# A change to a kernel

A Trainium2 kernel in Tile for eight cores. Each change is traced through the code before it is run; then its result is given, and at the end why.

## The inputs

From the reference program:

~~~python
kernel_name = 'mk_recurrent_d1_jaxref_r8_56355d'
~~~

The reference program's inputs, by name, type and shape, before any split over the cores:

~~~text
L0_attn_x: bfloat16 [4, 1024, 256]
L0_attn_w_q: bfloat16 [256, 256]
L0_attn_w_k: bfloat16 [256, 64]
L0_attn_w_v: bfloat16 [256, 64]
L0_attn_w_o: bfloat16 [256, 256]
L0_attn_attn_norm_w: bfloat16 [256]
L0_attn_moe_norm_w: bfloat16 [256]
L0_attn_gate_w: bfloat16 [256, 8]
L0_attn_w1: bfloat16 [8, 256, 128]
L0_attn_w3: bfloat16 [8, 256, 128]
L0_attn_w2: bfloat16 [8, 128, 256]
L0_ffn_gate_w: bfloat16 [704, 256]
L0_ffn_up_w: bfloat16 [704, 256]
L0_ffn_down_w: bfloat16 [256, 704]
L0_ffn_gate_s: bfloat16 [704]
L0_ffn_up_s: bfloat16 [704]
L0_ffn_down_s: bfloat16 [256]
~~~

## The kernel

This version passes the check below.

~~~python
from contextlib import ExitStack
import numpy as np
import concourse.bass as bass
import concourse.tile as tile
from concourse import mybir
from concourse.masks import make_identity
F32 = mybir.dt.float32
BF = mybir.dt.bfloat16
FP = mybir.dt.float16
FR = mybir.dt.float32r
AF = mybir.ActivationFunctionType
ALU = mybir.AluOpType
AX = mybir.AxisListType
ET = mybir.EngineType
EPS = 1e-5
NEG = -30000.0
def input_shard_spec():
    return {}
def _tables():
    half = 8
    inv = 1.0 / (10000.0 ** (np.arange(half, dtype=np.float64) / half))
    part = np.arange(128)
    a, i64 = part % 2, part // 2
    par = np.stack([a, 1 - a])
    posk = 128 * np.arange(8)[None, None, :] + (2 * i64 + par)[:, :, None]
    posq = 256 * np.arange(4)[None, None, :] + 2 * part[None, :, None] + np.arange(2)[:, None, None]
    def cs(pos, scale):
        ang = pos[..., None].astype(np.float32) * inv.astype(np.float32)
        c, s = np.cos(ang.astype(np.float64)) * scale, np.sin(ang.astype(np.float64)) * scale
        cc = np.repeat(c, 2, axis=-1)
        ss = np.stack([-s, s], axis=-1).reshape(cc.shape)
        return cc, ss
    kc, ks = cs(posk, 1.0)
    qc, qs = cs(posq, 0.25)
    mrow = -1.5 * np.sqrt(np.log(1.0 + posq))
    mask = np.where((2 * i64 + par)[:, :, None] > 2 * np.arange(64)[None, None, :] + np.arange(2)[:, None, None], NEG, 0.0)
    tab = np.concatenate([kc.reshape(2, 128, 128), ks.reshape(2, 128, 128), qc.reshape(2, 128, 64), qs.reshape(2, 128, 64), mrow, mask], 2)
    return tab.astype(np.float32)
def _tables_full():
    inv = (1.0 / (10000.0 ** (np.arange(8, dtype=np.float64) / 8))).astype(np.float32)
    ang = np.arange(1024, dtype=np.float32)[:, None] * inv[None, :]
    c, s = np.cos(ang.astype(np.float64)), np.sin(ang.astype(np.float64))
    rope = np.concatenate([np.repeat(c, 2, axis=-1), np.stack([-s, s], axis=-1).reshape(1024, 16)], 1)
    mask = np.where(np.arange(-1024, 1024)[None, :] > np.arange(128)[:, None], -1e30, 0.0)
    return rope.astype(np.float32), mask.astype(np.float32)
def kernel(tc, ins, outs):
    nc = tc.nc
    out = outs[0]
    V, S, G, PE = nc.vector, nc.scalar, nc.gpsimd, nc.tensor
    tab_d = nc.inline_tensor(_tables(), name="tabs")
    rope_np, fmask_np = _tables_full()
    rope_d = nc.inline_tensor(rope_np, name="rope_full")
    fmask_d = nc.inline_tensor(fmask_np, name="mask_full")
    x = ins["L0_attn_x"]
    with (
        tc.sbuf_pool(name="cst", bufs=1) as cst,
        tc.sbuf_pool(name="wk", bufs=2) as wk,
        tc.psum_pool(name="pss", bufs=2) as pss,
        tc.psum_pool(name="pso", bufs=1) as pso,
        tc.psum_pool(name="psm", bufs=3) as psm,
    ):
        wq = cst.tile([128, 2, 384], BF, name="wq")
        S.dma_start(out=wq[:, :, 256:320], in_=ins["L0_attn_w_k"].rearrange("(c d) n -> d c n", d=128))
        S.dma_start(out=wq[:, :, 320:384], in_=ins["L0_attn_w_v"].rearrange("(c d) n -> d c n", d=128))
        S.dma_start(out=wq[:, :, 0:256], in_=ins["L0_attn_w_q"].rearrange("(c d) n -> d c n", d=128))
        nwT = cst.tile([128, 2, 2], BF, name="nwT")
        S.dma_start(out=nwT[:, 0], in_=ins["L0_attn_attn_norm_w"][:].rearrange("(c d) -> d c", d=128))
        pid = nc.sync.partition_id()
        p_sp = pid % 2
        xb = x[bass.ds(pid // 2, 1), :, :].rearrange("b (j i p) d -> i (b j) p d", i=128, p=2)
        xs = cst.tile([128, 2, 4, 256], BF, name="xs")
        tab = cst.tile([128, 452], F32, name="tab_s")
        for j0, j1 in ((0, 1), (1, 4)):
            for a in range(2):
                nc.sync.dma_start(out=xs[:, a, j0:j1], in_=xb[:, j0:j1, bass.ds(p_sp if a == 0 else 1 - p_sp, 1), :].rearrange("i j a d -> i j (a d)"))
        nc.sync.dma_start(out=tab[:], in_=tab_d[bass.ds(p_sp, 1), :, :].rearrange("a p f -> (a p) f"))
        tabk_c = tab[:, 0:128].rearrange("p (b f) -> p b f", b=8)
        tabk_s = tab[:, 128:256].rearrange("p (b f t) -> p b f t", b=8, t=2)
        maskf = tab[:, 388:452]
        sc_b = cst.tile([128, 2, 6], BF, name="sc_b")
        dsB = cst.tile([128, 256], BF, name="dsB")
        nc.sync.dma_start(out=dsB[:], in_=ins["L0_ffn_down_s"][:].partition_broadcast(128))
        for n, nm in enumerate(("L0_ffn_gate_s", "L0_ffn_up_s")):
            nc.sync.dma_start(out=sc_b[:, n, 0:5], in_=ins[nm][0:640].rearrange("(k p) -> p k", p=128))
            nc.sync.dma_start(out=sc_b[:, n, 5:6], in_=ins[nm][576:704].rearrange("(k p) -> p k", p=128))
        gT = cst.tile([128, 2, 2, 704], BF, name="gT")
        dT = cst.tile([128, 6, 256], BF, name="dT")
        for n, nm in enumerate(("L0_ffn_gate_w", "L0_ffn_up_w")):
            for c in range(2):
                nc.sync.dma_start_transpose(gT[:, n, c, :], ins[nm][:, c * 128:(c + 1) * 128])
        for k in range(6):
            i0 = min(128 * k, 576)
            nc.sync.dma_start_transpose(dT[:, k, :], ins["L0_ffn_down_w"][:, i0:i0 + 128])
        wo = cst.tile([128, 2, 256], BF, name="wo")
        nc.sync.dma_start(out=wo[:], in_=ins["L0_attn_w_o"].rearrange("(c d) n -> d c n", d=128))
        gw = cst.tile([128, 2, 8], BF, name="gw")
        nc.sync.dma_start(out=gw[:], in_=ins["L0_attn_gate_w"].rearrange("(c d) n -> d c n", d=128))
        nc.sync.dma_start(out=nwT[:, 1], in_=ins["L0_attn_moe_norm_w"][:].rearrange("(c d) -> d c", d=128))
        w1 = cst.tile([128, 2, 8, 128], BF, name="w1")
        w3 = cst.tile([128, 2, 8, 128], BF, name="w3")
        w2 = cst.tile([128, 8, 256], BF, name="w2")
        for c in range(2):
            nc.sync.dma_start(out=w1[:, c], in_=ins["L0_attn_w1"][:, c * 128:(c + 1) * 128, :].rearrange("e d i -> d e i"))
            nc.sync.dma_start(out=w3[:, c], in_=ins["L0_attn_w3"][:, c * 128:(c + 1) * 128, :].rearrange("e d i -> d e i"))
        nc.sync.dma_start(out=w2[:], in_=ins["L0_attn_w2"].rearrange("e i d -> i e d"))
        epsb = cst.tile([128, 2], F32, name="epsb")
        V.memset(epsb[:, 0:1], EPS)
        V.memset(epsb[:, 1:2], EPS * EPS)
        dum = cst.tile([128, 2], F32, name="dum")
        S.activation(dum[:, 0:1], epsb[:, 0:1], AF.Sqrt)
        mhalf = cst.tile([128, 1], F32, name="mhalf")
        G.memset(mhalf[:], -0.5)
        identf = cst.tile([128, 128], F32, name="identf")
        make_identity(nc, identf[:])
        identh = cst.tile([128, 128], FP, name="identh")
        G.tensor_copy(identh[:], identf[:])
        ident = cst.tile([128, 128], BF, name="ident")
        G.tensor_copy(ident[:], identf[:])
        zero = cst.tile([128, 512], BF, name="zero")
        V.memset(zero[:], 0.0)
        Kp = cst.tile([128, 8, 4, 64], FP, name="Kp")
        V.memset(Kp[:, :, :, 48:64].bitcast(mybir.dt.uint16), 0x3C00)
        Qp = cst.tile([128, 4, 16, 64], FP, name="Qp")
        G.memset(Qp[:, :, :, 48:64], 0.0)
        Va = cst.tile([128, 8, 4, 32], FP, name="Va")
        G.memset(Va[:, :, :, 17:32], 0.0)
        G.memset(Va[:, :, :, 16:17], 1.0)
        wr = cst.tile([128, 2, 384], FR, name="wr")
        S.copy(wr[:, :, 256:384], wq[:, :, 256:384])
        for c in range(2):
            for gp in range(2):
                S.copy(wr[:, c, 128 * gp:128 * gp + 128].rearrange("p (r g f) -> p r g f", r=4, g=2),
                       wq[:, c, 128 * gp:128 * gp + 128].rearrange("p (g r f) -> p r g f", r=4, g=2))
        nwf = cst.tile([128, 2, 2], F32, name="nwf")
        V.tensor_copy(nwf[:, 0], nwT[:, 0])
        xnT = cst.tile([128, 2, 4, 128, 2], FR, name="xnT")
        xoT = cst.tile([128, 2, 4, 128], FP, name="xoT")
        xno = cst.tile([128, 4, 256], FP, name="xno")
        KT = [cst.tile([128, 2, 8, 128], FP, name=f"KT{gg}") for gg in range(2)]
        for gg in range(2):
            G.memset(KT[gg][64 - 64 * gg:128 - 64 * gg], 0.0)
        QT = cst.tile([128, 2, 4, 4, 128], FP, name="QT")
        gff = cst.tile([128, 4, 256], BF, name="gff")
        hd = cst.tile([128, 6, 512], BF, name="hd")
        maskb = cst.tile([128, 64], BF, name="maskb")
        keep = cst.tile([128, 64], BF, name="keep")
        scf = cst.tile([128, 2, 6], F32, name="scf")
        sch = cst.tile([128, 6], F32, name="sch")
        scp = cst.tile([128, 6], F32, name="scp")
        mine = [cst.tile([128, 256], BF, name=f"mine{j}") for j in range(4)]
        rzs = cst.tile([128, 4, 16], F32, name="rzs")
        okm = cst.tile([128, 16], BF, name="okm")
        G.memset(okm[:], 0.0)
        oks = cst.tile([128, 8, 16], BF, name="oks")
        ones = cst.tile([128, 1], BF, name="ones")
        G.memset(ones[:], 1.0)
        every = [cst.tile([128, 8, 256], BF, name=f"every{j}") for j in range(4)]
        lnst = {}
        def stats(t0, t1):
            n = t1 - t0
            st = cst.tile([128, 2, n, 6], F32, name=f"st{t0}")
            mv = cst.tile([128, 2, n, 2], F32, name=f"mv{t0}")
            for u in range(n):
                for a in range(2):
                    V.bn_stats(st[:, a, u], xs[:, a, t0 + u])
                    V.bn_aggr(mv[:, a, u], st[:, a, u])
            sd = cst.tile([128, 3, n], F32, name=f"sd{t0}")
            rr = cst.tile([128, 3, n], F32, name=f"rr{t0}")
            nb = cst.tile([128, n], F32, name=f"nb{t0}")
            def finish():
                if t0 < 2:
                    S.activation(sd[:, 0:2], mv[:, :, :, 1], AF.Sqrt, bias=epsb[:, 1:2], scale=1.0 + EPS)
                    S.activation(sd[:, 2], mv[:, 0, :, 1], AF.Sqrt, bias=epsb[:, 0:1])
                    if t0 == 1:
                        S.activation(dum[:, 1:2], sd[:, 0, 0:1], AF.Exp)
                    yield
                    V.reciprocal(rr[:], sd[:])
                else:
                    G.tensor_scalar(sd[:, 0:2], mv[:, :, :, 1], 1.0 + EPS, EPS * EPS, ALU.mult, ALU.add)
                    G.tensor_scalar(sd[:, 2], mv[:, 0, :, 1], EPS, 0.0, ALU.add, ALU.add)
                    G.tensor_tensor(rr[:], sd[:], mhalf[:].unsqueeze(2).to_broadcast([128, 3, n]), ALU.pow)
                    yield
                for u in range(n):
                    V.tensor_scalar(nb[:, u:u + 1], mv[:, 0, u, 0:1], rr[:, 2, u:u + 1], -1.0, ALU.mult, ALU.mult)
                    lnst[t0 + u] = (mv[:, :, u], rr[:, :, u], nb[:, u:u + 1])
                yield
            return finish()
        def center(j):
            mv, rr, nb = lnst[j]
            xc = wk.tile([128, 2, 256], F32, name="xc")
            for a in range(2):
                V.tensor_scalar(xc[:, a], xs[:, a, j], mv[:, a, 0:1], rr[:, a:a + 1], ALU.subtract, ALU.mult)
            return xc
        heavy = [False]
        def prep(j, xc, pre=False):
            for _ in (0,):
                pTs = []
                big = pss.tile([128, 2, 512], F32, name="sp") if pre else None
                for c in range(2):
                    pT = big[:, c, 0:256].rearrange("p (a i) -> p a i", a=2) if pre else psm.tile([128, 2, 128], F32, name="pT", tag="m")
                    for a in range(2):
                        PE.transpose(pT[:, a], xc[:, a, c * 128:(c + 1) * 128], identf[:])
                    pTs.append(pT)
                yield
                if j == 2:
                    yield
                    yield
                for c in range(2):
                    S.activation(xnT[:, c, j].rearrange("p i a -> p a i"), pTs[c][:] if not pre else pTs[c], AF.Copy, scale=nwf[:, 0, c:c + 1])
                yield
            b0 = 2 * j
            pk = psm.tile([128, 2, 128], F32, name="pk", tag="m")
            for hh in range(2):
                for c in range(2):
                    PE.matmul(pk[:, hh], xnT[:, c, j, 64 * hh:64 * hh + 64].rearrange("p i a -> p (i a)"), wr[:, c, 256:384], start=c == 0, stop=c == 1)
            pq = psm.tile([128, 256], F32, name="pq", tag="m")
            for c in range(2):
                PE.matmul(pq[:], xnT[:, c, j, :, 0], wr[:, c, 0:256], start=c == 0, stop=c == 1)
            yield
            heavy[0] = not pre
            k1 = wk.tile([128, 2, 4, 16], F32, name="k1")
            k2 = wk.tile([128, 2, 4, 8, 2], F32, name="k2")
            k3 = wk.tile([128, 2, 4, 16], F32, name="k3")
            kv = pk[:, :, 0:64].rearrange("p h (g f t) -> p h g f t", g=4, t=2)
            kp = Kp[:, b0:b0 + 2].rearrange("p b g s -> p (b g) s")
            k3v = k3[:].rearrange("p h g f -> p (h g) f")
            qc = tab[:, 256 + 16 * j:272 + 16 * j]
            qs = tab[:, 320 + 16 * j:336 + 16 * j].rearrange("p (f t) -> p f t", t=2)
            qv = pq[:].rearrange("p (h f t) -> p h f t", h=16, t=2)
            q1 = wk.tile([128, 16, 16], F32, name="q1")
            q2 = wk.tile([128, 16, 8, 2], F32, name="q2")
            q3 = wk.tile([128, 16, 16], F32, name="q3")
            l1 = wk.tile([128, 16], F32, name="l1")
            qp = Qp[:, j]
            def kcos():
                V.tensor_tensor(k1[:], pk[:, :, 0:64].rearrange("p h (g f) -> p h g f", g=4),
                                tabk_c[:, b0:b0 + 2].unsqueeze(2).to_broadcast([128, 2, 4, 16]), ALU.mult)
            def ksin(t):
                V.tensor_tensor(k2[:, :, :, :, t], kv[:, :, :, :, 1 - t],
                                tabk_s[:, b0:b0 + 2, :, t].unsqueeze(2).to_broadcast([128, 2, 4, 8]), ALU.mult)
            def ksum():
                V.tensor_tensor(k3[:], k1[:], k2[:].rearrange("p h g f t -> p h g (f t)"), ALU.add)
                G.tensor_copy(kp[:, :, 0:16], k3v)
            def khi():
                V.tensor_copy(kp[:, :, 32:48], k3v)
            def klo():
                V.tensor_tensor(kp[:, :, 16:32], k3v, kp[:, :, 32:48], ALU.subtract)
            def vals():
                (S.copy if j == 0 else V.tensor_copy)(Va[:, b0:b0 + 2, :, 0:16], pk[:, :, 64:128].rearrange("p h (g f) -> p h g f", g=4))
            def qcos():
                V.tensor_tensor(q1[:], pq[:].rearrange("p (h f) -> p h f", h=16), qc.unsqueeze(1).to_broadcast([128, 16, 16]), ALU.mult)
            def qsin(t):
                V.tensor_tensor(q2[:, :, :, t], qv[:, :, :, 1 - t], qs[:, :, t].unsqueeze(1).to_broadcast([128, 16, 8]), ALU.mult)
            def qsum():
                (G if j == 3 else V).tensor_tensor(q3[:], q1[:], q2[:].rearrange("p h f t -> p h (f t)"), ALU.add)
                (S.copy if pre else G.tensor_copy)(qp[:, :, 0:32].rearrange("p h (u f) -> p h u f", u=2), q3[:].unsqueeze(2).to_broadcast([128, 16, 2, 16]))
            def ql1():
                V.tensor_reduce(l1[:], q3[:], axis=AX.X, op=ALU.add, apply_absolute_value=True)
            def qmax():
                V.tensor_scalar(qp[:, :, 48], l1[:], tab[:, 384 + j:385 + j], None, ALU.mult)
            def qlo():
                (G if j == 3 else V).tensor_tensor(qp[:, :, 32:48], q3[:], qp[:, :, 0:16], ALU.subtract)
            def ktrans():
                if j == 0:
                    pkt = pss.tile([128, 2, 1024], FP, name="sp0", tag="sp")[:, 0, 0:512].rearrange("p (g h i) -> p g h i", g=2, h=2)
                else:
                    pkt = psm.tile([128, 2, 2, 128], FP, name="pkt", tag="m")[:]
                for hh in range(2):
                    for gp in range(2):
                        PE.transpose(pkt[:, gp, hh], Kp[:, b0 + hh, 2 * gp:2 * gp + 2].rearrange("p g s -> p (g s)"), identh[:])
                yield
                for gg in range(2):
                    (S.copy if j == 0 else V.tensor_copy)(KT[gg][64 * gg:64 * gg + 64, :, b0:b0 + 2, :], pkt[64 * gg:64 * gg + 64])
                yield
            def qtrans():
                pqt = psm.tile([128, 2, 4, 128], FP, name="pqt", tag="m")
                for gp in range(2):
                    for r in range(4):
                        PE.transpose(pqt[:, gp, r], Qp[:, j, 8 * gp + 2 * r:8 * gp + 2 * r + 2].rearrange("p g s -> p (g s)"), identh[:])
                yield
                if j == 0:
                    V.tensor_copy(QT[:, 0, j], pqt[:, 0])
                    S.copy(QT[:, 1, j], pqt[:, 1])
                else:
                    V.tensor_copy(QT[:, :, j], pqt[:])
                yield
            if j == 1:
                qcos(), qsin(0), qsin(1)
                yield
                qsum(), kcos(), ql1(), ksin(0), qmax(), ksin(1), qlo(), ksum(), vals(), khi(), klo()
                yield
                yield from qtrans()
                yield from ktrans()
                return
            kcos(), ksin(0), ksin(1), qcos(), ksum(), qsin(0), khi(), qsin(1), klo(), qsum(), vals()
            if not pre:
                yield
                yield
            ql1(), qmax(), qlo()
            heavy[0] = False
            yield
            yield from ktrans()
            yield from qtrans()
        def own(j):
            mv, rr, nb = lnst[j]
            if j == 0:
                S.activation(xno[:, j], xs[:, 0, j], AF.Identity, bias=nb, scale=rr[:, 2:3])
            else:
                V.tensor_scalar(xno[:, j], xs[:, 0, j], mv[:, 0, 0:1], rr[:, 2:3], ALU.subtract, ALU.mult)
        def ownT(jj):
            pX = psm.tile([128, 2, 2, 128], FP, name="pX", tag="m")
            for u in range(2):
                for c in range(2):
                    PE.transpose(pX[:, c, u], xno[:, 2 * jj + u, c * 128:(c + 1) * 128], identh[:])
            yield
            S.copy(xoT[:, :, 2 * jj:2 * jj + 2], pX[:])
            yield
        def ffn_scales():
            G.tensor_copy(nwf[:, 1], nwT[:, 1])
            G.tensor_copy(scf[:], sc_b[:])
            G.tensor_scalar(sch[:], scf[:, 0], 0.5, 0.0, ALU.mult, ALU.add)
            G.tensor_tensor(scp[:], sch[:], scf[:, 1], ALU.mult)
            G.memset(scp[0:64, 5:6], 0.0)
            G.tensor_scalar(dsB[:], dsB[:], 0.5, 0.0, ALU.mult, ALU.add)
        def ffn_scale_down(k):
            G.tensor_tensor(dT[:, k], dT[:, k], dsB[:], ALU.mult)
        early = [False]
        def ffn_hidden(k):
            i0 = min(128 * k, 576)
            pg = psm.tile([128, 512], F32, name="pg", tag="m")
            for c in range(2):
                PE.matmul(pg[:], gT[:, 0, c, i0:i0 + 128], xoT[:, c].rearrange("p j i -> p (j i)"), start=c == 0, stop=c == 1)
            yield
            th = wk.tile([128, 512], BF, name="thf")
            S.activation(th[:], pg[:], AF.Tanh, scale=sch[:, k:k + 1])
            sg = wk.tile([128, 512], BF, name="sg")
            V.scalar_tensor_tensor(sg[:], th[:], 1.0, pg[:], ALU.add, ALU.mult)
            early[0] = False
            yield
            pu = psm.tile([128, 512], F32, name="pu", tag="m")
            for c in range(2):
                PE.matmul(pu[:], gT[:, 1, c, i0:i0 + 128], xoT[:, c].rearrange("p j i -> p (j i)"), start=c == 0, stop=c == 1)
            yield
            V.scalar_tensor_tensor(hd[:, k, :], pu[:], scp[:, k:k + 1], sg[:], ALU.mult, ALU.mult)
            early[0] = k < 5
            yield
        def ffn_out(j):
            py = psm.tile([128, 256], F32, name="py", tag="m")
            for k in range(6):
                PE.matmul(py[:], hd[:, k, j * 128:(j + 1) * 128], dT[:, k], start=k == 0, stop=k == 5)
            yield
            th = wk.tile([128, 256], BF, name="thg")
            S.activation(th[:], py[:], AF.Tanh)
            V.scalar_tensor_tensor(gff[:, j], th[:], 1.0, py[:], ALU.add, ALU.mult)
            yield
        units = [(j, b, gp) for j in range(4) for b in range(2 * j + 2) for gp in range(2)]
        sps, Os, aos = {}, {}, {}
        def geom(n):
            j, b, gp = units[n]
            lo = 64 if b == 2 * j + 1 else 0
            return j, b, gp, lo, 128 - lo
        def masked_later(j, b):
            return (j, b) in ((2, 4), (2, 5), (3, 6))
        def scores(n):
            if n >= len(units):
                return
            j, b, gp, lo, w = geom(n)
            sp = sps[n] if n in sps else pss.tile([128, 2, 512], F32, name="sp")
            diag = b >= 2 * j and not masked_later(j, b)
            for gg in range(2):
                PE.matmul(sp[:, gg, 0:4 * w], KT[gg][:, gp, b, :], QT[:, gp, j, :, lo:128], start=True, stop=not diag)
            if diag:
                for gg in range(2):
                    PE.matmul(sp[:, gg, 0:4 * w].rearrange("p (r q) -> p r q", r=4)[:, :, 0:64], ident[:],
                              maskb[:].unsqueeze(1).to_broadcast([128, 4, 64]), start=False, stop=True)
            sps[n] = sp
        def expo(n):
            j, b, gp, lo, w = geom(n)
            pt = wk.tile([128, 2, 512], BF, name="pt", bufs=4)
            S.activation(pt[:, :, 0:4 * w], sps.pop(n)[:, :, 0:4 * w], AF.Exp)
            return pt
        def causal(n, pt):
            j, b, gp, lo, w = geom(n)
            if masked_later(j, b):
                pv4 = pt[:, :, 0:4 * w].rearrange("p g (r q) -> p g r q", r=4)[:, :, :, 0:64]
                V.tensor_tensor(pv4, pv4, keep[:].unsqueeze(1).unsqueeze(1).to_broadcast([128, 2, 4, 64]), ALU.mult)
        def pv(n, pts):
            j, b, gp, lo, w = geom(n)
            if b == 0:
                Os[j] = pso.tile([128, 4, 128], F32, name="O")
            for g in range(4):
                PE.matmul(Os[j][32 * g:32 * g + 32, :, lo:128], Va[:, b, g, :], pts[g // 2][:, g % 2, 0:4 * w].rearrange("p (r q) -> p r q", r=4),
                          start=b == 0, stop=b == 2 * j + 1, tile_position=(0, 32 * g))
        def finalize(j):
            ot = wk.tile([128, 4, 128], F32, name="ot")
            S.copy(ot[:], Os[j][:])
            aos[j] = ot
        def gap():
            yield
            yield
        def post(j, narrow=False, tail=False):
            yield from post_tile(None, xno[:, j], gff[:, j], xs[:, 0, j], mine[j][:], j, narrow, tail)
        def post_tile(ao, xn, gf, xr, dst, j=None, narrow=False, tail=False):
            if tail:
                both0 = pss.tile([128, 2, 512], F32, name="sp")
            def fill(n):
                if tail:
                    for i in range(n):
                        PE.matmul(both0[:, i % 2, :], zero[:, 0:128], zero[:], start=True, stop=True)
            fill(2)
            if ao is None:
                pao = psm.tile([128, 4, 4, 32], F32, name="pao", tag="m")
                for r in range(4):
                    PE.transpose(pao[:, r].rearrange("p g f -> p (g f)"), aos[j][:, r], identf[:])
                fill(3)
                yield
                rz = rzs[:, j].rearrange("p (a b) -> p a b", a=4)
                V.reciprocal(rz, pao[:, :, :, 16])
                ao = wk.tile([128, 16, 16], FP, name="ao")
                V.tensor_tensor(ao[:].rearrange("p (g r) f -> p r g f", g=4), pao[:, :, :, 0:16], rz.unsqueeze(3).to_broadcast([128, 4, 4, 16]), ALU.mult)
                yield
            pat = psm.tile([128, 2, 128], FP, name="pat", tag="m")
            for c in range(2):
                PE.transpose(pat[:, c], ao[:].rearrange("p h f -> p (h f)")[:, c * 128:(c + 1) * 128], identh[:])
            fill(2)
            yield
            aoT = wk.tile([128, 2, 128], FP, name="aoT")
            V.tensor_copy(aoT[:], pat[:])
            yield
            po = psm.tile([128, 256], F32, name="po", tag="m")
            for c in range(2):
                PE.matmul(po[:], aoT[:, c], wo[:, c], start=c == 0, stop=c == 1)
            fill(9)
            yield
            s1 = wk.tile([128, 256], F32, name="s1")
            V.tensor_tensor(s1[:], po[:], xn, ALU.add)
            if tail:
                clip = wk.tile([128, 64], F32, name="clip")
                V.tensor_scalar(clip[:], rzs[:].rearrange("p a b -> p (a b)"), 1e-30, 1e30, ALU.max, ALU.min)
                V.tensor_tensor(clip[:], clip[:], rzs[:].rearrange("p a b -> p (a b)"), ALU.is_equal)
                V.tensor_reduce(okm[:, 0:1], clip[:], axis=AX.X, op=ALU.min)
            if j in (1, 2):
                yield
                yield
            sq = wk.tile([128, 256], BF, name="sq")
            ss = wk.tile([128, 1], F32, name="ss")
            S.activation(sq[:], s1[:], AF.Square, accum_out=ss[:])
            yield
            yield
            rstd = wk.tile([128, 1], F32, name="rstd")
            ms = wk.tile([128, 1], F32, name="ms")
            V.tensor_scalar(ms[:], ss[:], 1.0 / 256, EPS, ALU.mult, ALU.add)
            G.tensor_tensor(rstd[:], ms[:], mhalf[:], ALU.pow)
            hm = wk.tile([128, 256], FP, name="hm")
            V.tensor_scalar(hm[:], s1[:], rstd[:], None, ALU.mult)
            if tail:
                send_flag()
            base = wk.tile([128, 256], F32, name="base")
            def make_base():
                G.tensor_tensor(base[:], s1[:], gf, ALU.mult)
                G.tensor_tensor(base[:], base[:], xr, ALU.add)
            if tail:
                make_base()
            yield
            pht = psm.tile([128, 2, 128], FP, name="pht", tag="m")
            for c in range(2):
                PE.transpose(pht[:, c], hm[:, c * 128:(c + 1) * 128], identh[:])
            yield
            hmT = wk.tile([128, 2, 128], FP, name="hmT")
            for c in range(2):
                V.tensor_scalar(hmT[:, c], pht[:, c], nwf[:, 1, c:c + 1], None, ALU.mult)
            yield
            hT = wk.tile([128, 8, 128], BF, name="hT")
            cw = wk.tile([128, 8], BF, name="cw")
            def proj(w, hh, dst):
                for e4 in range(4):
                    for c in range(2):
                        PE.matmul(dst[:, e4], w[:, c, hh * 4 + e4], hmT[:, c], start=c == 0, stop=c == 1)
            def gu(hh):
                pg = psm.tile([128, 4, 128], F32, name="pg2", tag="m")
                pu = psm.tile([128, 4, 128], F32, name="pu2", tag="m")
                proj(w1, hh, pg)
                proj(w3, hh, pu)
                return pg, pu
            def silu(pg):
                sg = wk.tile([128, 4, 128], BF, name="sg2")
                if tail:
                    S.activation(sg[:], pg[:], AF.Silu)
                else:
                    th2 = wk.tile([128, 4, 128], BF, name="th2")
                    S.activation(th2[:], pg[:], AF.Tanh, scale=0.5)
                    V.scalar_tensor_tensor(sg[:], th2[:], 1.0, pg[:], ALU.add, ALU.mult)
                return sg
            def mul(sg, pu):
                su = wk.tile([128, 4, 128], BF, name="su2")
                V.tensor_tensor(su[:], pu[:], sg[:], ALU.mult)
                return su
            def act(pg, pu):
                return mul(silu(pg), pu)
            def cmat(hh):
                pc = psm.tile([128, 4, 128], F32, name="pc2", tag="m")
                for e4 in range(4):
                    e = hh * 4 + e4
                    PE.matmul(pc[:, e4], cw[:, e:e + 1].to_broadcast([128, 128]), ident[:], start=True, stop=True)
                return pc
            pl = psm.tile([128, 8], F32, name="pl", tag="m")
            for c in range(2):
                PE.matmul(pl[:], hmT[:, c], gw[:, c], start=c == 0, stop=c == 1)
            if tail:
                pg0 = both0[:, 0].rearrange("p (e t) -> p e t", e=4)
                pu0 = pss.tile([128, 2, 512], F32, name="sp")[:, 0].rearrange("p (e t) -> p e t", e=4)
                pg1 = psm.tile([128, 4, 128], F32, name="pg2", tag="m")
                proj(w1, 0, pg0)
                proj(w3, 0, pu0)
                proj(w1, 1, pg1)
            elif not narrow:
                gu0 = gu(0)
            yield
            lg = wk.tile([128, 8], F32, name="lg")
            V.tensor_copy(lg[:], pl[:])
            mx = wk.tile([128, 8], F32, name="mx")
            V.max(mx[:], lg[:])
            nb_ = wk.tile([128, 1], F32, name="nb_")
            V.tensor_scalar(nb_[:], mx[:, 0:1], mx[:, 1:2], -0.5, ALU.add, ALU.mult)
            ge = wk.tile([128, 8], F32, name="ge")
            V.tensor_scalar(ge[:], lg[:], mx[:, 1:2], 0.5 if tail else 0.25, ALU.is_ge, ALU.mult)
            th = wk.tile([128, 8], F32, name="th")
            def weights():
                S.activation(th[:], lg[:], AF.Tanh, bias=nb_[:])
                V.scalar_tensor_tensor(cw[:], th[:], 1.0, ge[:], ALU.add, ALU.mult)
            if narrow:
                yield
                gu0 = gu(0)
                yield
                weights()
            if tail:
                sg0 = silu(pg0)
                weights()
                pc0 = cmat(0)
                pu1 = psm.tile([128, 4, 128], F32, name="pu2", tag="m")
                proj(w3, 1, pu1)
                sg1 = silu(pg1)
                su0 = mul(sg0, pu0)
                V.tensor_tensor(hT[:, 0:4], pc0[:], su0[:], ALU.mult)
                pc1 = cmat(1)
                pcs = wk.tile([128, 4, 128], BF, name="pcs")
                S.copy(pcs[:], pc1[:])
                su1 = mul(sg1, pu1)
                V.tensor_tensor(hT[:, 4:8], pcs[:], su1[:], ALU.mult)
            else:
                su0 = act(*gu0)
                yield
                gu1 = gu(1)
                yield
                if not narrow:
                    weights()
                su1 = act(*gu1)
                yield
                pc = [cmat(hh) for hh in range(2)]
                yield
                for hh, su in enumerate((su0, su1)):
                    V.tensor_tensor(hT[:, 4 * hh:4 * hh + 4], pc[hh][:], su[:], ALU.mult)
                make_base()
            yield
            py = psm.tile([128, 256], F32, name="py2", tag="m")
            for e in range(8):
                PE.matmul(py[:], hT[:, e], w2[:, e], start=e == 0, stop=e == 7)
            yield
            s2 = wk.tile([128, 256], F32, name="s2")
            V.tensor_tensor(s2[:], py[:], gf, ALU.mult)
            (V if tail else G).tensor_tensor(dst, s2[:], base[:], ALU.add)
            yield
        with ExitStack() as es:
            es.enter_context(tc.manual_schedule(engines={ET.PE, ET.Activation, ET.DVE, ET.Pool}))
            def chain(*gens):
                for g in gens:
                    yield from (g() if callable(g) else g)
            def run(g, parts):
                for _ in range(parts):
                    next(g, None)
            warm = pss.tile([128, 2, 512], F32, name="sp")
            for n in range(10):
                PE.matmul(warm[:, n % 2, 0:240], zero[:, 0:128], zero[:, 0:240], start=True, stop=True)
            def keep_warm(n):
                for i in range(n):
                    PE.matmul(sps[0][:, i % 2, :], zero[:, 0:128], zero[:], start=True, stop=True)
            fin0 = stats(0, 1)
            run(fin0, 2)
            p0 = prep(0, center(0), pre=True)
            run(p0, 1)
            fin1 = stats(1, 2)
            run(p0, 1)
            run(fin1, 1)
            fin2 = stats(2, 3)
            run(fin2, 1)
            G.tensor_copy(maskb[:], maskf)
            G.tensor_scalar(keep[:], maskf, -1.0, 1.0, ALU.is_ge, ALU.mult)
            run(p0, 1)
            run(fin1, 1)
            p1 = prep(1, center(1), pre=True)
            run(p1, 2)
            sps[0] = pss.tile([128, 2, 512], F32, name="sp")
            keep_warm(3)
            run(p0, 2)
            run(p1, 1)
            run(p0, 1)
            run(p1, 1)
            keep_warm(1)
            run(p0, 2)
            scores(0)
            run(p1, 1)
            scores(1)
            run(fin2, 1)
            ffn_scales()
            cc = flag = okinc = None
            def send(j):
                nonlocal cc
                if cc is None:
                    cc = es.enter_context(tc.collective(replica_groups=[list(range(8))], shared_outs=[e[:] for e in every] + [oks[:]], sems=5))
                inc = cc.remote_dma_broadcast_einops(every[j][:], mine[j][:], remote_sem=cc.sems[j], repeat="R p f -> S p R f")
                if j == 3:
                    load_flag()
                cc.wait_inc(cc.sems[j], inc, acquire=[every[j][:]])
                for b in range(4):
                    nc.sync.dma_start(out=out[b, 256 * j:256 * j + 256, :].rearrange("(i p) d -> i p d", p=2), in_=every[j][:, 2 * b:2 * b + 2])
            def send_flag():
                nonlocal okinc
                okinc = cc.remote_dma_broadcast_einops(oks[:], okm[:], remote_sem=cc.sems[4], repeat="R p f -> S p R f")
            def load_flag():
                nonlocal flag
                cc.wait_inc(cc.sems[4], okinc, acquire=[oks[:]])
                okb = wk.tile([128, 1], BF, name="okb")
                V.tensor_reduce(okb[:], oks[:, :, 0], axis=AX.X, op=ALU.min)
                pcount = psm.tile([128, 1], F32, name="pcount", tag="m")
                PE.matmul(pcount[0:1, :], okb[:], ones[:], start=True, stop=True)
                bad = cst.tile([128, 1], mybir.dt.int32, name="bad")
                V.tensor_scalar(bad[0:1, :], pcount[0:1, :], 127.5, None, ALU.is_lt)
                flag = nc.values_load(bad[0:1, 0:1])
            def sends(j):
                send(j)
                yield
                yield
            cur = [0]
            early[0] = False
            def hold(n):
                while cur[0] < n:
                    yield
            laneA = chain(p1, lambda: prep(2, xcs[2]), lambda: prep(3, xcs[3]),
                          lambda: post(0, True), lambda: sends(0), lambda: post(1, True), lambda: sends(1))
            laneB = chain(ownT(0), gap(), ownT(1), *[f for k in range(6) for f in ((lambda k=k: ffn_hidden(k)),)], *[(lambda j=j: ffn_out(j)) for j in range(4)], lambda: hold(26), lambda: post(2, True), lambda: sends(2))
            pts = []
            xcs = {}
            fin = None
            next(laneA)
            for n in range(len(units)):
                cur[0] = n
                pts.append(expo(n))
                if fin is not None:
                    finalize(fin)
                    fin = None
                if n == 2:
                    fin3 = stats(3, 4)
                    run(fin3, 1)
                if n == 5:
                    run(fin3, 1)
                if n in (0, 1, 3, 5):
                    own({0: 0, 1: 1, 3: 2, 5: 3}[n])
                if n == 0:
                    scores(2)
                run(laneA, 1)
                if n == 0:
                    xcs[2] = center(2)
                if n >= 5:
                    run(laneB, 1)
                if n == 6:
                    xcs[3] = center(3)
                ahead = early[0] and not heavy[0]
                if ahead:
                    run(laneB, 1)
                if n:
                    scores(n + 2)
                j, b, gp, lo, w = geom(n)
                causal(n, pts[-1])
                late = masked_later(j, b)
                if gp == 1 and not late:
                    pv(n, pts[-2:])
                run(laneA, 1)
                if n >= 4 and not ahead:
                    run(laneB, 1)
                if gp == 1:
                    if late:
                        pv(n, pts[-2:])
                    if b == 2 * j + 1:
                        fin = j
                if 6 <= n < 12:
                    ffn_scale_down(n - 6)
            finalize(3)
            S.activation(dum[:, 1:2], epsb[:, 0:1], AF.Silu)
            p3 = post(3, tail=True)
            more = True
            while more:
                a1 = next(p3, 1)
                a2 = next(laneA, 1)
                a3 = next(laneB, 1)
                more = not (a1 and a2 and a3)
            send(3)
        with tc.If(flag != 0), tc.sbuf_pool(name="slow", bufs=1) as sl:
            kT = sl.tile([16, 4, 1024], F32, name="kT")
            Vb = sl.tile([128, 8, 64], F32, name="Vb")
            def norm(xt):
                st = sl.tile([128, 6], F32, name="st_s")
                mv = sl.tile([128, 2], F32, name="mv_s")
                V.bn_stats(st[:], xt)
                V.bn_aggr(mv[:], st[:])
                sd = sl.tile([128, 2], F32, name="sd_s")
                S.activation(sd[:, 0:1], mv[:, 1:2], AF.Sqrt, bias=epsb[:, 1:2], scale=1.0 + EPS)
                S.activation(sd[:, 1:2], mv[:, 1:2], AF.Sqrt, bias=epsb[:, 0:1])
                rr = sl.tile([128, 2], F32, name="rr_s")
                V.reciprocal(rr[:], sd[:])
                xc = sl.tile([128, 256], F32, name="xc_s")
                V.tensor_scalar(xc[:], xt, mv[:, 0:1], rr[:, 0:1], ALU.subtract, ALU.mult)
                xT = sl.tile([128, 2, 128], FR, name="xT_s")
                pT = psm.tile([128, 2, 128], F32, name="pT_s", tag="m")
                for c in range(2):
                    PE.transpose(pT[:, c], xc[:, c * 128:(c + 1) * 128], identf[:])
                for c in range(2):
                    V.tensor_scalar(xT[:, c], pT[:, c], nwf[:, 0, c:c + 1], None, ALU.mult)
                return xT, mv, rr
            def rope(o, p, tb, nh):
                t1 = sl.tile([128, 16, 16], F32, name="t1_s")
                t2 = sl.tile([128, 16, 8, 2], F32, name="t2_s")
                V.tensor_tensor(t1[:, 0:nh], p.rearrange("p (h f) -> p h f", h=nh), tb[:, 0:16].unsqueeze(1).to_broadcast([128, nh, 16]), ALU.mult)
                pv_ = p.rearrange("p (h f t) -> p h f t", h=nh, t=2)
                sn = tb[:, 16:32].rearrange("p (f t) -> p f t", t=2)
                for t in range(2):
                    V.tensor_tensor(t2[:, 0:nh, :, t], pv_[:, :, :, 1 - t], sn[:, :, t].unsqueeze(1).to_broadcast([128, nh, 8]), ALU.mult)
                V.tensor_tensor(o, t1[:, 0:nh], t2[:, 0:nh].rearrange("p h f t -> p h (f t)"), ALU.add)
            with tc.For_i(0, 4) as b:
                with tc.For_i(0, 8) as k:
                    xt = sl.tile([128, 256], BF, name="xt")
                    nc.sync.dma_start(out=xt[:], in_=x[bass.ds(b, 1), bass.ds(k * 128, 128), :].rearrange("b p d -> (b p) d"))
                    xT, _, _ = norm(xt[:])
                    pk = psm.tile([128, 128], F32, name="pk_s", tag="m")
                    for c in range(2):
                        PE.matmul(pk[:], xT[:, c], wr[:, c, 256:384], start=c == 0, stop=c == 1)
                    kr = sl.tile([128, 4, 16], F32, name="kr_s")
                    rq = sl.tile([128, 32], F32, name="rq")
                    nc.sync.dma_start(out=rq[:], in_=rope_d[bass.ds(k * 128, 128), :])
                    rope(kr[:], pk[:, 0:64], rq, 4)
                    V.tensor_copy(Vb[:, bass.ds(k, 1)], pk[:, 64:128].unsqueeze(1))
                    pt_ = psm.tile([16, 4, 128], F32, name="pt_s", tag="m")
                    for g in range(4):
                        PE.transpose(pt_[:, g], kr[:, g], identf[:])
                    V.tensor_copy(kT[:, :, bass.ds(k * 128, 128)], pt_[:])
                with tc.For_i(0, 8) as t:
                    xt = sl.tile([128, 256], BF, name="xt")
                    nc.sync.dma_start(out=xt[:], in_=x[bass.ds(b, 1), bass.ds(t * 128, 128), :].rearrange("b p d -> (b p) d"))
                    rq = sl.tile([128, 32], F32, name="rq")
                    nc.sync.dma_start(out=rq[:], in_=rope_d[bass.ds(t * 128, 128), :])
                    fm = sl.tile([128, 1024], F32, name="fm")
                    nc.sync.dma_start(out=fm[:], in_=fmask_d[:, bass.ds(1024 - t * 128, 1024)])
                    xT, mv, rr = norm(xt[:])
                    xn = sl.tile([128, 256], FP, name="xn_s")
                    V.tensor_scalar(xn[:], xt[:], mv[:, 0:1], rr[:, 1:2], ALU.subtract, ALU.mult)
                    pq = psm.tile([128, 256], F32, name="pq_s", tag="m")
                    for c in range(2):
                        PE.matmul(pq[:], xT[:, c], wr[:, c, 0:256], start=c == 0, stop=c == 1)
                    qr = sl.tile([128, 16, 16], F32, name="qr_s", tag="xc_s")
                    rope(qr[:], pq[:], rq, 16)
                    qT = sl.tile([16, 16, 128], F32, name="qT_s")
                    for h4 in range(4):
                        pt_ = psm.tile([16, 4, 128], F32, name="pt_s", tag="m")
                        for u in range(4):
                            PE.transpose(pt_[:, u], qr[:, 8 * (h4 // 2) + 2 * u + h4 % 2], identf[:])
                        V.tensor_copy(qT[:, 4 * h4:4 * h4 + 4], pt_[:])
                    ao = sl.tile([128, 16, 16], FP, name="ao_s")
                    with tc.For_i(0, 4) as g, tc.For_i(0, 4) as u:
                        h = g * 4 + u
                        sp = pss.tile([128, 2, 512], F32, name="sp")
                        qh = sl.tile([16, 128], F32, name="qh")
                        V.tensor_copy(qh[:], qT[:, bass.ds(h, 1)].rearrange("p a q -> p (a q)"))
                        for w in range(2):
                            PE.matmul(sp[:, w], qh[:], kT[:, bass.ds(g, 1), 512 * w:512 * w + 512].rearrange("p a k -> p (a k)"), start=True, stop=True)
                        sm = sl.tile([128, 1024], F32, name="sm")
                        V.tensor_tensor(sm[:], sp[:].rearrange("p u k -> p (u k)"), fm[:], ALU.add)
                        mx = sl.tile([128, 1], F32, name="mx_s")
                        V.tensor_reduce(mx[:], sm[:], axis=AX.X, op=ALU.max)
                        V.tensor_scalar(mx[:], mx[:], -0.25, None, ALU.mult)
                        zs = sl.tile([128, 1], F32, name="zs")
                        S.activation(sm[:], sm[:], AF.Exp, bias=mx[:], scale=0.25, accum_out=zs[:])
                        pT2 = sl.tile([128, 8, 128], F32, name="pT2")
                        for w in range(2):
                            ptt = psm.tile([128, 4, 128], F32, name="ptt", tag="m")
                            for v in range(4):
                                k = 4 * w + v
                                PE.transpose(ptt[:, v], sm[:, k * 128:(k + 1) * 128], identf[:])
                            V.tensor_copy(pT2[:, 4 * w:4 * w + 4], ptt[:])
                        poh = psm.tile([128, 16], F32, name="poh", tag="m")
                        for k in range(8):
                            PE.matmul(poh[:], pT2[:, k], Vb[:, k, bass.ds(g * 16, 16)], start=k == 0, stop=k == 7)
                        V.reciprocal(zs[:], zs[:])
                        V.tensor_scalar(ao[:, bass.ds(h, 1)], poh[:].unsqueeze(1), zs[:], None, ALU.mult)
                    pX = psm.tile([128, 2, 128], FP, name="pX_s", tag="m")
                    for c in range(2):
                        PE.transpose(pX[:, c], xn[:, c * 128:(c + 1) * 128], identh[:])
                    xnTs = sl.tile([128, 2, 128], FP, name="xnT_s")
                    V.tensor_copy(xnTs[:], pX[:])
                    hds = sl.tile([128, 6, 128], BF, name="hd_s")
                    for k in range(6):
                        i0 = min(128 * k, 576)
                        pgu = [psm.tile([128, 128], F32, name="pgu_s", tag="m") for _ in range(2)]
                        for n in range(2):
                            for c in range(2):
                                PE.matmul(pgu[n][:], gT[:, n, c, i0:i0 + 128], xnTs[:, c], start=c == 0, stop=c == 1)
                        th = sl.tile([128, 128], BF, name="th_s")
                        S.activation(th[:], pgu[0][:], AF.Tanh, scale=sch[:, k:k + 1])
                        sg = sl.tile([128, 128], BF, name="sg_s")
                        V.scalar_tensor_tensor(sg[:], th[:], 1.0, pgu[0][:], ALU.add, ALU.mult)
                        V.scalar_tensor_tensor(hds[:, k], pgu[1][:], scp[:, k:k + 1], sg[:], ALU.mult, ALU.mult)
                    py = psm.tile([128, 256], F32, name="py_s", tag="m")
                    for k in range(6):
                        PE.matmul(py[:], hds[:, k], dT[:, k], start=k == 0, stop=k == 5)
                    thg = sl.tile([128, 256], BF, name="thg_s")
                    S.activation(thg[:], py[:], AF.Tanh)
                    gfs = sl.tile([128, 256], BF, name="gf_s")
                    V.scalar_tensor_tensor(gfs[:], thg[:], 1.0, py[:], ALU.add, ALU.mult)
                    res = sl.tile([128, 256], BF, name="res_s")
                    for _ in post_tile(ao, xn[:], gfs[:], xt[:], res[:]):
                        pass
                    nc.sync.dma_start(out=out[bass.ds(b, 1), bass.ds(t * 128, 128), :].rearrange("b p d -> (b p) d"), in_=res[:])
~~~

## The check

Each version is built for the chip and then run in the instruction-level simulator with its race detector on. The run must end, and the outputs must be finite and agree with the reference within bounds. A version can fail by a data race, a semaphore race, a deadlock, NaN or inf, wrong values, a read of memory that it has not written, or a refusal by the build. The simulator fills memory that was never written with NaN and refuses most reads of bytes that still belong to an earlier tile. Tile gives a tile its slot at its first write; tiles of one tag take their slots in the order in which the code first writes them, while other ready work may be reordered; a deadlock over slots is found when the kernel is built. The race detector takes semaphore waits and drains, with what follows from them, as order. Queue order serves between TensorE's matmuls and transposes, except in the row-tile case below; on another engine it does not order a compute instruction's write after an earlier compute instruction's read, whatever the distance. It also counts as data races, when nothing orders them, two engines on one PSUM bank and 32-partition quadrant, reads included; two matmuls from different row tiles of one tiling mode into one bank and quadrant; and two Pool instructions in which different Q7 cores both read or both write the same 16 partitions, the cores being counted from each operand's start partition. A wait on an engine's compute instruction covers its earlier compute instructions. Most reads of SBUF or PSUM bytes last written under another tensor's name are refused, padding included.

## Change 1, to the kernel above

~~~diff
--- before.py
+++ after.py
@@ -439,7 +439,7 @@
                 V.tensor_scalar(clip[:], rzs[:].rearrange("p a b -> p (a b)"), 1e-30, 1e30, ALU.max, ALU.min)
                 V.tensor_tensor(clip[:], clip[:], rzs[:].rearrange("p a b -> p (a b)"), ALU.is_equal)
                 V.tensor_reduce(okm[:, 0:1], clip[:], axis=AX.X, op=ALU.min)
-            if j in (1, 2):
+            if j == 2:
                 yield
                 yield
             sq = wk.tile([128, 256], BF, name="sq")
@@ -647,7 +647,7 @@
                     yield
             laneA = chain(p1, lambda: prep(2, xcs[2]), lambda: prep(3, xcs[3]),
                           lambda: post(0, True), lambda: sends(0), lambda: post(1, True), lambda: sends(1))
-            laneB = chain(ownT(0), gap(), ownT(1), *[f for k in range(6) for f in ((lambda k=k: ffn_hidden(k)),)], *[(lambda j=j: ffn_out(j)) for j in range(4)], lambda: hold(26), lambda: post(2, True), lambda: sends(2))
+            laneB = chain(ownT(0), gap(), ownT(1), *[f for k in range(6) for f in ((lambda k=k: ffn_hidden(k)),)], *[(lambda j=j: ffn_out(j)) for j in range(4)], lambda: hold(24), lambda: post(2, True), lambda: sends(2))
             pts = []
             xcs = {}
             fin = None
~~~

### Trace

1. Hunks.
   - Hunk 1: `if j in (1, 2):` becomes `if j == 2:`. Post(1) loses two yields after `s1`, so its later pieces are traced two laneA calls earlier. No shape or index changes.
   - Hunk 2: `hold(26)` becomes `hold(24)`. Post(2) on laneB may start up to two units earlier. Affected: psm tag "m" (3 slots) and the wk tags with 2 slots, such as `ot`, `ao`, `su2`, `hT`.

2. Unit numbering. The units per j are 4, 8, 12 and 16, so j=2 covers n=12..23 and j=3 covers n=24..39. `fin = j` is set at n=23 and `finalize(2)` runs at n=24, before either lane. Does post(2) find `aos[2]`? `while cur[0] < n` blocks until cur is 24, and the laneB call comes after `finalize(fin)` in that trip. The key exists.

3. LaneB arrival. One call falls at n=4. From n=5 there are two per trip, since the second is taken either under `ahead` or under `not ahead`. Yields before hold: ownT 2, gap 2, ownT 2, six ffn_hidden of 4, four ffn_out of 2, total 38. Calls at trip n are 2(n-4) and 2(n-4)+1. Call 38 is n=23 first, and call 39 enters hold with cur=23 and yields. Call 40, the first at n=24, starts post(2). It formerly started at n=26.

4. LaneA arrival. p1 has 9 yields, 5 of them run before the lane; `next(laneA)` makes 6. n=0 gives 7 and 8, n=1 gives 9 and then prep(2)'s first of 12. Prep(3), with 10, begins at n=7 second. Post(0), with 20, begins at n=12 second and its twentieth is n=22 first. Then sends(0) takes two, and post(1) begins at n=23 second.

5. Are `gff[:, 1]` and `gff[:, 2]` written before `make_base`? ffn_out(1) and ffn_out(2) finish by n=22, while make_base is at n=32 or later. They are.

6. Number the pieces of post with narrow as Q1..Q20: Q13 is gu(0), Q14 weights and `su0 = act(*gu0)`, Q15 gu(1), Q16 `su1 = act(*gu1)`, Q17 the two cmat, Q18 the `hT` products. Post(2) has two extra yields after Q5.
   - Post(1) now: Q2,Q3 at n=24; Q12,Q13 at n=29; Q14,Q15 at n=30; Q16,Q17 at n=31; Q18 at n=32 first.
   - Post(2) now: Q1,Q2 at n=24; Q5 at n=26; Q9,Q10 at n=29; Q11,Q12 at n=30; Q13,Q14 at n=31.
   - Before the change: post(1) Q18 at n=33 first laneA call, post(2) Q14 at n=33 second laneB call, which is after it.

7. PSUM tag "m". At n=29 `pht` of post(2) plus post(1)'s `pg2`,`pu2` make three. At n=30 `pl` plus two make three. At n=31 post(2)'s gu(0) holds two when post(1)'s two `pc2` come, so four tiles. Does the second `pc2` close a cycle by itself? It needs a release of `pg2` or `pu2`, read in post(2) Q14 by ScalarE and VectorE. The tanh and the `sg2` product use only matmuls already issued, so `pg2` can be freed. The `pu2` reader is the `su2` product, so its own slot matters next.

8. Tag `su2` in wk, 2 slots: `su = wk.tile([128, 4, 128], BF, name="su2")`.
   - n=30 laneA first: post(1) su0 takes one slot.
   - n=31 laneA first: post(1) su1 takes the other.
   - n=31 laneB second: post(2) su0 needs a third.
   - The readers of the first two are `V.tensor_tensor(hT[:, 4 * hh:4 * hh + 4], pc[hh][:], su[:], ALU.mult)`, traced in Q18 at n=32 laneA first.

   Could an earlier reader release a slot? `su0` and `su1` are read only in that loop. Could VectorE run it first? The code stands under `tc.manual_schedule(engines={ET.PE, ET.Activation, ET.DVE, ET.Pool})`, so VectorE keeps the traced order. The Trainium skill's PSUM page calls the VectorE queue strict FIFO. The write `V.tensor_tensor(su[:], pu[:], sg[:], ALU.mult)` of post(2) waits for the release of a `su2` slot, and that release waits for the `hT` products standing behind it on VectorE. That is a cycle on one engine.

9. Remaining places. `ot` of j=2 takes the slot freed by j=0, read at n=12. `s1`, `base` and `hT` have one live tile for each of post(1) and post(2), so two slots serve. Sends(1) at n=33 and sends(2) at n=35 keep their old order, on separate `cc.sems[j]`.

10. Weighing. The `su2` cycle does not depend on timing: three tiles are needed from two slots, with the releasing instruction later on the same ordered engine. The build should meet it before any value is computed. The forecast is a deadlock over slots.

Verdict before the run: it deadlocks (chance of passing: 4 in 100).

### Result

The version deadlocked.

~~~text
concourse.bass_interp.DeadlockException: Deadlock detected!
Tile su2_1232 (needed by I-1233, InstTensorTensor from kernel.py::496) is waiting for a slot of tag 'su2' (without tag= or offset=, a tile's tag is its name) of pool 'wk' (bufs=2); all of that tag's slots are held by su2_1146, su2_1189.
Tile pg2_1240 (needed by I-1242, InstMatmult from kernel.py::478) is waiting for a slot of tag 'm' of pool 'psm' (bufs=3); all of that tag's slots are held by pc2_1216, pc2_1221, pu2_1192.
If the tiles on a line above must be live at the same time, raise bufs= for their tag or give some of them another tag.
Core 0, ins I-1236, InstTensorTensor from kernel.py::562 deadlocked waiting for instruction I-1233, InstTensorTensor from kernel.py::496 to start in instruction I-1236
Core 0, ins I-1237, InstTensorTensor from kernel.py::562 deadlocked waiting for instruction I-1236, InstTensorTensor from kernel.py::562 to start in instruction I-1237
Core 0, ins I-1243, InstMatmult from kernel.py::478 deadlocked waiting for instruction I-1242, InstMatmult from kernel.py::478 to start in instruction I-1243
Core 0, ins I-1244, InstMatmult from kernel.py::478 deadlocked waiting for instruction I-1243, InstMatmult from kernel.py::478 to start in instruction I-1244
Core 0, ins I-1247, InstMatmult from kernel.py::478 deadlocked waiting for instruction I-1246, InstMatmult f
~~~

## Trying a fix

Step 8 found it: su2_1146 and su2_1189 are post(1)'s, su2_1232 post(2)'s, I-1233 its product, I-1236 and I-1237 the releasing `hT` products behind it. pg2_1240 waits on pu2_1192, which I-1233 reads. Post(2) needs its own slots; tag `pcs`, idle until post(3), has two alike.

~~~diff
--- before.py
+++ after.py
@@ -493,5 +493,5 @@
                 return sg
             def mul(sg, pu):
-                su = wk.tile([128, 4, 128], BF, name="su2")
+                su = wk.tile([128, 4, 128], BF, name="su2", tag="pcs" if j == 2 else "su2")
                 V.tensor_tensor(su[:], pu[:], sg[:], ALU.mult)
                 return su
~~~

Post(2)'s product gets a slot at n=31, frees pu2, and VectorE reaches post(1)'s `hT` products; both precede gu(1) of post(2) at n=32. Its two `su2` tiles fit the two `pcs` slots and are read at n=33, before post(3) writes `pcs`. Shapes and dtype match, so no byte is added. After n=31 at most three "m" tiles are live. The fourth at n=31 is freed by work not behind it. What remains is a race that the deadlock hid. Chance of passing: 90 in 100.

The patched version passed the check.

The run confirms that two separate slots for post(2)'s products break the cycle, and no second fault showed; it was not run on a chip. The patch cures the fault for the check with both hunks kept, without adding a slot. It gives up only the independence of `pcs`: post(3)'s `pcs` must wait for the release of a slot that post(2) used. No run tested either hunk alone.

## Why change 1 failed

The rule, borne out by the message and the code: a new tile of a full tag needs the release of one of the tiles that hold its slots, so the readers of all of them may not wait for the new tile's first write. Here they stand behind it on VectorE, which `tc.manual_schedule` keeps in traced order. Before the change post(1)'s `hT` products were traced at n=33 in the first laneA call, ahead of post(2)'s first `su2` write in that trip's second laneB call.

On a chip. The build stops while the instructions are being ordered, so no program exists and nothing reaches a chip.

The trace in hindsight. The forecast was right, and step 8 decided it. The recount agrees with steps 3, 4 and 6: 38 laneB yields before hold, post(2) starting at call 40 (n=24), post(1) starting at n=23, Q18 at n=32, and post(2)'s Q14 at n=31. Step 7's open doubt is settled as well: `pc2_1216` and `pc2_1221` both hold slots, so post(2)'s first `pg2` was freed and the "m" tag did not start the cycle. The patched version leaves the four-tile moment of tag "m" at n=31 as it was and passes, which bears this out.

To carry over. When a yield or a hold count shifts two interleaved generators that share a two-slot tag, recount the trips and check that at least one of the two older tiles can be released without the third tile's first write: its last readers may not stand behind that write on the same manually ordered engine, nor wait for it through another engine.
